# A change to a kernel

A Trainium2 kernel in raw Bass. Each change is traced through the code before it is run; then its result is given, and at the end why.

## The kernel

This version passes the check below. Parts that the changes do not touch are left out, as marked.

~~~python
from contextlib import ExitStack
import concourse.bass as bass
from concourse import mybir
ALU = mybir.AluOpType
ACT = mybir.ActivationFunctionType
F32 = mybir.dt.float32
F32R = mybir.dt.float32r
AX_X = mybir.AxisListType.X
P = 128
TILES = 4
BLOCK = P * TILES
LN_EPS = 1e-5
# ... lines 13 to 24 left out
def value(n):
    return n.register * n.mul + n.off if isinstance(n, Affine) else n
class Blk:
# ... lines 28 to 36 left out
    def turn(self):
        return self.b * (self.per_batch // 2) + self.j // 2
    def plus(self, k):
        j = self.j + k
        b = self.b + j // self.per_batch if not 0 <= j < self.per_batch else self.b
        if isinstance(b, int) and b >= self.batches:
            return None
        return Blk(b, j % self.per_batch, self.batches, self.per_batch)
class Flag:
    def __init__(self, sem, per, ahead=0):
        self.sem, self.per, self.ahead = sem, per, ahead
    def at(self, n, k=None):
        return value((n + self.ahead) * self.per + (self.per if k is None else k))
    def grant(self, eng):
        eng.sem_inc(self.sem, self.ahead * self.per)
def settle(eng, paces):
    eng.sem_inc(paces[eng.engine])
def loop_blocks(eng, batches, per_batch, body):
    with eng.Fori(0, batches - 1, 1) as b:
        for j in range(per_batch):
            own = Affine(eng.snap(b + (j + 1)), 1, -(j + 1))
            body(Blk(own, j, batches, per_batch))
    for j in range(per_batch):
        body(Blk(batches - 1, j, batches, per_batch))
# ... lines 61 to 63 left out
    def sb(self, name, shape, dt=F32):
        return self.stack.enter_context(self.nc.sbuf_tensor(self.prefix + name, shape, dt))
# ... lines 66 to 69 left out
    def flag(self, name, per, ahead=0):
        return Flag(self.sem(name), per, ahead)
def rows(dram, blk, width):
    return dram[bass.ds(value(blk.s * BLOCK), BLOCK), :].rearrange("(t p) c -> p t c", p=P)
def product(eng, out, pairs, begin=True, end=True):
    n = 3 * len(pairs)
    i = 0
    for (ah, al), (bh, bl) in pairs:
        for a, b in ((ah, bl), (ah, bh), (al, bh)):
            last = eng.matmul(out, a, b, start=(begin and i == 0), stop=(end and i == n - 1))
            i += 1
    return last
def stage1(nc, t, d):
    B, NB, C = d["B"], d["NB"], d["C"]
    H = 8
    with ExitStack() as st:
# ... lines 86 to 95 left out
        negmur = c.sb("negmur", [P, 2, TILES])
        hT_hi = c.sb("hT_hi", [P, 2, BLOCK], F32R)
# ... lines 98 to 104 stand in the diff
        wq_hi = c.sb("wq_hi", [P, 2, C], F32R)
        wq_lo = c.sb("wq_lo", [P, 2, C], F32R)
        wm = c.sb("wm", [P, 2, C])
        w1 = c.sb("w1", [P, 2, 2 * C])
# ... lines 109 to 113 left out
        gT = c.sb("gT", [P, 2, C])
# ... lines 115 to 117 left out
        gw_st_hi = c.sb("gw_st_hi", [P, 2, 2 * C], F32R)
        gw_st_lo = c.sb("gw_st_lo", [P, 2, 2 * C], F32R)
# ... lines 120 to 125 left out
        qp = [c.ps(f"qp{i}", [P, 2, C]) for i in range(2)]
        kvp = [c.ps(f"kvp{i}", [P, 2, C]) for i in range(2)]
        misc = [c.ps(f"misc{i}", [P, 2 * C]) for i in range(2)]
# ... lines 129 to 131 left out
        x_in = [c.flag(f"x_in{i}", 16) for i in range(2)]
# ... lines 133 to 143 left out
        h_ready = c.flag("h_ready", TILES)
        base_ready = c.flag("base_ready", TILES)
        base_out = [c.flag(f"base_out{i}", 16) for i in range(2)]
        transposed = c.flag("transposed", 2)
        hi_ready = c.flag("hi_ready", 2)
        lo_ready = c.flag("lo_ready", 2)
        q_done = c.flag("q_done", 2)
        neg_ready = c.flag("neg_ready", 2)
        q_copied = c.flag("q_copied", 2)
        exp_ready = c.flag("exp_ready", 2)
# ... lines 154 to 160 stand in the diff
        g_done = c.flag("g_done", 1)
        gT_done = c.flag("gT_done", 1)
        gT_copied = c.flag("gT_copied", 1)
        gw_done = c.flag("gw_done", 2)
        fold_hi = c.flag("fold_hi", 3)
        fold_lo = c.flag("fold_lo", 3, ahead=1)
        fold_out = c.flag("fold_out", 16 * 5, ahead=1)
        x2d, feat2d, base2d = t["x2d"], t["feat"], t["base"]
        paces = {e.engine: c.sem(f"pace_{k}") for k, e in enumerate((nc.sync, nc.gpsimd, nc.vector))}
        with nc.Block() as block:
            @block.sync
            def _(sp):
# ... lines 173 to 177 left out
                for k in (0, 1):
                    blk = first.plus(k)
                    sp.dma_start(x[:, blk.par, :, :], rows(x2d, blk, C)).then_inc(x_in[blk.par].sem, 16)
# ... lines 181 to 183 left out
                sp.dma_start(w1[:, :, :], t["W1"].rearrange("(h p) n -> p h n", p=P)).then_inc(small_in, 16)
                sp.dma_start(w2_raw[:, :, :], t["W2"].rearrange("(h p) n -> p h n", p=P)).then_inc(small_in, 16)
                E, D = d["E"], d["D"]
                for k, name in enumerate(("Wqe", "Wke", "Wve")):
                    for half in range(2):
                        dst = w_raw[:, half * E * 3 * D:(half + 1) * E * 3 * D].rearrange("p (e n) -> p e n", e=E)
                        sp.dma_start(dst[:, :, k * D:(k + 1) * D],
# ... lines 191 to 209 stand in the diff
                        sp.wait_ge(fold_hi.sem, fold_hi.at(blk.b))
                        settle(sp, paces)
                        sp.wait_ge(fold_lo.sem, fold_lo.at(blk.b))
                        settle(sp, paces)
# ... lines 214 to 217 left out
                        sp.dma_start(t["gw_hi"][r, :], gw_st_hi[:, :, :].bitcast(F32).rearrange("p h n -> p (h n)")).then_inc(fold_out.sem, 16)
                        sp.dma_start(t["gw_lo"][r, :], gw_st_lo[:, :, :].bitcast(F32).rearrange("p h n -> p (h n)")).then_inc(fold_out.sem, 16)
                loop_blocks(sp, B, NB, body)
                turns = B * NB // 2
                for par in range(2):
                    sp.wait_ge(base_out[par].sem, base_out[par].at(turns - 1))
                    sp.wait_ge(feat_out[par].sem, feat_out[par].at(turns - 1))
                sp.wait_ge(fold_out.sem, fold_out.at(B - 1))
                settle(sp, paces)
            @block.gpsimd
            def _(pool):
                summed.grant(pool)
# ... lines 230 to 238 left out
                for k in range(4):
                    pool.wait_ge(consts, 7 + k)
# ... lines 241 to 246 stand in the diff
                    pool.tensor_scalar(negmu[:, p, :], mv[:, p, :, 0], -1.0, None, ALU.mult).then_inc(pool_small.sem, 1)
                    pool.wait_ge(pool_small.sem, pool_small.at(blk.s, 1))
                    pool.tensor_tensor(rstd[:, p, :], ve[:, p, :], t["minus_half"][:, 0:TILES], ALU.pow).then_inc(pool_small.sem, 1)
                    pool.wait_ge(pool_small.sem, pool_small.at(blk.s, 3))
                    settle(pool, paces)
                    pool.tensor_scalar(rstd1[:, p, :], rstd[:, p, :], 1.0, None, ALU.add).then_inc(pool_small.sem, 1)
                    pool.tensor_tensor(negmur[:, p, :], negmu[:, p, :], rstd[:, p, :], ALU.mult).then_inc(pool_small.sem, 1)
                first = Blk(0, 0, B, NB)
                pool.wait_ge(consts, 11)
                row_scales(first)
                row_scales(first.plus(1))
                pool.wait_ge(gate_dve, 2)
                pool.tensor_tensor(simn[:, 1, :], simn[:, 0, :], t["half"][:, 0:8], ALU.pow).then_inc(gate_pool, 1)
                pool.wait_ge(gate_pool, 1)
                pool.tensor_scalar(simn[:, 0, :], simn[:, 1, :], NORM_EPS, None, ALU.max).then_inc(gate_pool, 1)
                pool.wait_ge(gate_pool, 2)
                pool.tensor_tensor(simn[:, 2, :], simn[:, 0, :], t["minus_one"][:, 0:8], ALU.pow).then_inc(gate_pool, 1)
                pool.wait_ge(gate_act, 1)
# ... lines 265 to 278 stand in the diff
                        cols = bass.ds(value(blk.s * n), n)
                        pool.tensor_copy(hi[:, cols], raw[:, cols]).then_inc(w_split.sem, 1)
                        parts.append((raw[:, cols], hi[:, cols], lo[:, cols]))
# ... lines 282 to 295 stand in the diff
                fold_lo.grant(dve)
# ... lines 297 to 300 left out
                def moments(blk):
                    p = blk.par
                    dve.wait_ge(x_in[p].sem, x_in[p].at(blk.turn))
                    for i in range(TILES):
                        dve.bn_stats(stats[:, p, i, :], x[:, p, i, :]).then_inc(st_ready.sem, 1)
                    dve.wait_ge(st_ready.sem, st_ready.at(blk.s))
                    settle(dve, paces)
                    for i in range(TILES):
                        dve.bn_aggr(mv[:, p, i, :], stats[:, p, i, :]).then_inc(mv_ready.sem, 1)
# ... lines 310 to 315 stand in the diff
                def split_low(blk):
                    for half in range(2):
# ... lines 318 to 331 stand in the diff
                moments(first.plus(1))
                normalise(first)
                normalise(first.plus(1))
# ... lines 335 to 339 left out
                dve.tensor_copy(simn[:, 0, :], misc[0][:, 0:8]).then_inc(gate_dve, 1)
# ... lines 341 to 348 left out
                split_low(first)
# ... lines 350 to 378 stand in the diff
            def _(act):
                def split_high(blk):
# ... lines 381 to 393 stand in the diff
                def residual(blk):
# ... lines 395 to 400 stand in the diff
                act.wait_ge(small_in, 16 * 5)
# ... lines 402 to 418 stand in the diff
                        act.activation(ks_st[:, :], misc[0][:, 0:C], ACT.Copy).then_inc(ks_copied.sem, 1)
                        act.wait_ge(g_done.sem, g_done.at(blk.b))
# ... lines 421 to 441 stand in the diff
                        cols = slice(i * P, (i + 1) * P)
                        last = product(pe, qp[i // 2][:, i % 2, :],
                                       [((hT_hi[:, hf, cols], hT_lo[:, hf, cols]), (wq_hi[:, hf, :], wq_lo[:, hf, :]))
                                        for hf in range(2)])
                        if i % 2:
                            last.then_inc(q_done.sem, 1)
# ... lines 448 to 450 left out
                for half in range(2):
                    last = pe.matmul(misc[0][:, 0:8], ones[:, :], simsq[:, half, :], start=(half == 0), stop=(half == 1))
# ... lines 453 to 479 stand in the diff
                    pe.wait_ge(kv_masked.sem, kv_masked.at(blk.b))
                    for half in range(2):
                        last = pe.matmul(misc[1][:, half * C:(half + 1) * C], kvT[:, half, :], wm[:, half, :], start=True, stop=True)
                    last.then_inc(g_done.sem, 1)
                    for nh in range(2):
                        for half in range(2):
# ... lines 486 to 497 stand in the diff
    W3 = 3 * D
    CH = TILES * E
    with ExitStack() as st:
        c = Ctx(nc, st, "b_")
        feat = c.sb("feat", [P, 2, TILES, C])
# ... lines 503 to 537 left out
        before = c.sb("before", [P, E, E])
# ... lines 539 to 554 left out
        F = [c.ps(f"F{i}", [P, BLOCK]) for i in range(4)]
# ... lines 556 to 607 left out
        first = Blk(0, 0, B, NB)
# ... lines 609 to 613 left out
        paces = {e.engine: c.sem(f"pace_{k}") for k, e in enumerate((nc.sync, nc.gpsimd, nc.vector))}
        with nc.Block() as block:
            @block.sync
            def _(sp):
                for g in (*x1_out, *route_out, *v_out, *qk_out):
                    g.grant(sp)
                def load_feat(blk):
                    sp.dma_start(feat[:, blk.par, :, :], rows(t["feat"], blk, C)).then_inc(feat_in[blk.par].sem, 16)
                def load_base(blk):
                    sp.dma_start(base[:, blk.par, :, :], rows(t["base"], blk, C)).then_inc(base_in[blk.par].sem, 16)
# ... lines 624 to 635 left out
                load_feat(first.plus(1))
                load_base(first.plus(1))
                for dst, name in ((g1b, "g1"), (g2b, "g2"), (b1b, "b1"), (b2b, "b2")):
                    sp.dma_start(dst[:, :], t[name].partition_broadcast(P)).then_inc(setup_in, 16)
                def body(blk):
                    nxt, after = blk.plus(1), blk.plus(2)
                    if after is not None:
                        sp.wait_ge(fz_ready.sem, fz_ready.at(blk.s))
                        settle(sp, paces)
                        load_feat(after)
                        sp.wait_ge(res_ready.sem, res_ready.at(blk.s))
                        settle(sp, paces)
                        load_base(after)
                    if blk.j == NB - 2 and after is not None:
                        sp.wait_ge(prod_ready.sem, prod_ready.at(nxt.s))
                        settle(sp, paces)
                        load_ksum(after.b)
                        sp.wait_ge(hid_done.sem, hid_done.at(nxt.s))
                        settle(sp, paces)
                        load_fold(after.b)
                    sp.wait_ge(v_lo_ready.sem, v_lo_ready.at(blk.s))
                    settle(sp, paces)
                    sp.dma_start(rows(t["v_hi"], blk, D), v_hi[:, blk.par, :, :].bitcast(F32)).then_inc(v_out[blk.par].sem, 16)
                    sp.dma_start(rows(t["v_lo"], blk, D), v_lo[:, blk.par, :, :].bitcast(F32)).then_inc(v_out[blk.par].sem, 16)
                    cols = bass.ds(value(blk.s * BLOCK), BLOCK)
                    for name, src, ready in (("T_hi", qk_hi, qk_hi_ready), ("T_lo", qk_lo, qk_lo_ready)):
                        sp.wait_ge(ready.sem, ready.at(blk.s))
                        settle(sp, paces)
                        for i, w in enumerate("qk"):
                            sp.dma_start(t[w + name][:, cols], src[:, blk.par, i, :].bitcast(F32)).then_inc(qk_out[blk.par].sem, 16)
                    if nxt is not None:
                        store_front(nxt)
                def store_front(blk):
                    sp.wait_ge(x1_steps.sem, x1_steps.at(blk.s))
                    settle(sp, paces)
                    sp.dma_start(rows(t["x1"], blk, C), x1[:, blk.par, :, :]).then_inc(x1_out[blk.par].sem, 16)
                    sp.wait_ge(route_ready.sem, route_ready.at(blk.s))
                    settle(sp, paces)
                    sp.dma_start(rows(t["route"], blk, E), route[:, blk.par, :, :]).then_inc(route_out[blk.par].sem, 16)
                store_front(first)
                loop_blocks(sp, B, NB, body)
                for par in range(2):
                    for g in (x1_out, route_out, v_out, qk_out):
                        sp.wait_ge(g[par].sem, g[par].at(turns - 1))
                        settle(sp, paces)
            @block.gpsimd
            def _(pool):
                v_lo_ready.grant(pool)
                route_ready.grant(pool)
                pool.memset(before[:, :, :], 1.0).then_inc(setup, 1)
                pool.wait_ge(setup, 1)
                pool.affine_select(out=before[:, :, :], in_=before[:, :, :], compare_op=ALU.is_gt, fill=0.0, base=0,
                                   pattern=[[1, E], [-1, E]], channel_multiplier=0).then_inc(setup, 1)
                pool.wait_ge(setup, 2)
                pool.tensor_scalar(notbefore[:, :, :], before[:, :, :], -1.0, 1.0, ALU.mult, ALU.add).then_inc(setup, 1)
                pool.wait_ge(setup_in, 64)
                pool.tensor_tensor(b12[:, :], b1b[:, :], b2b[:, :], ALU.add).then_inc(setup, 1)
                pool.wait_ge(setup, 4)
                def ksum_product(blk):
                    pool.wait_ge(feat_in[blk.par].sem, feat_in[blk.par].at(blk.turn))
# ... lines 696 to 700 left out
                def normalise_feat(blk):
                    pool.wait_ge(den_ready.sem, den_ready.at(blk.s))
                    settle(pool, paces)
                    pool.tensor_scalar(den[:, 1, :], den[:, 0, :], ATTN_EPS, None, ALU.add).then_inc(z_steps.sem, 1)
# ... lines 705 to 710 left out
                def residual(blk):
                    pool.wait_ge(base_in[blk.par].sem, base_in[blk.par].at(blk.turn))
                    pool.wait_ge(x1_out[blk.par].sem, x1_out[blk.par].at(blk.turn - 1))
                    pool.tensor_tensor(x1[:, blk.par, :, :], base[:, blk.par, :, :],
                                       b12[:, :].unsqueeze(1).to_broadcast([P, TILES, C]), ALU.add).then_inc(res_ready.sem, 1)
                def rstds(blk, n):
                    pool.wait_ge(mv_ready.sem, mv_ready.at(blk.s, (n + 1) * TILES))
                    settle(pool, paces)
                    pool.tensor_scalar(ve[:, n, :], mv[:, n, :, 1], LN_EPS, None, ALU.add).then_inc(rstd_steps.sem, 1)
# ... lines 720 to 729 left out
                    pool.tensor_tensor(nrm[:, 1, :], nrm[:, 0, :], t["half"][:, 0:TILES], ALU.pow).then_inc(rn_steps.sem, 1)
# ... lines 731 to 737 left out
                def routing(blk):
# ... lines 739 to 743 left out
                    pool.tensor_tensor(halves[:, :, 0:4], expo[:, 1, :, 0:4], expo[:, 1, :, 4:8], ALU.add).then_inc(route_steps.sem, 1)
                    pool.wait_ge(route_steps.sem, route_steps.at(blk.s, 2))
                    pool.tensor_tensor(halves[:, :, 4:6], halves[:, :, 0:2], halves[:, :, 2:4], ALU.add).then_inc(route_steps.sem, 1)
                    pool.wait_ge(route_steps.sem, route_steps.at(blk.s, 3))
                    pool.tensor_tensor(total[:, 0, :], halves[:, :, 4], halves[:, :, 5], ALU.add).then_inc(route_steps.sem, 1)
# ... lines 749 to 751 left out
                    pool.wait_ge(route_out[p].sem, route_out[p].at(blk.turn - 1))
                    pool.tensor_tensor(route[:, p, :, :], expo[:, 1, :, :],
                                       total[:, 1, :].unsqueeze(2).to_broadcast([P, TILES, E]), ALU.mult).then_inc(route_ready.sem, 1)
                def v_low(blk, i):
                    p = blk.par
                    if i == 0:
                        pool.wait_ge(v_out[p].sem, v_out[p].at(blk.turn - 1))
# ... lines 759 to 770 left out
                def body(blk):
                    nxt, after = blk.plus(1), blk.plus(2)
# ... lines 773 to 789 left out
            def _(act):
                def f_high(blk):
                    for half in range(2):
                        act.wait_ge(f_transposed.sem, f_transposed.at(blk.s, half + 1))
                        act.activation(fT_hi[:, half, :], F[half][:, :], ACT.Copy).then_inc(f_hi.sem, 1)
# ... lines 795 to 803 left out
                def h2_high(blk):
                    for half in range(2):
                        act.wait_ge(h2_transposed.sem, h2_transposed.at(blk.s, half + 1))
                        act.activation(h2T_hi[:, blk.par, half, :], F[2 + half][:, :], ACT.Copy).then_inc(h2_hi.sem, 1)
# ... lines 808 to 827 left out
                def body(blk):
                    nxt, after = blk.plus(1), blk.plus(2)
                    if nxt is not None:
                        for k in range(4):
                            hidden_high(nxt, k)
                        normalise_x1(nxt)
                    v_high(blk, 0)
                    v_high(blk, 1)
                    if nxt is not None:
                        h2_high(nxt)
                        gate_exp(nxt)
                    v_high(blk, 2)
                    v_high(blk, 3)
                    if after is not None:
                        f_high(after)
                    qk_high(blk)
                loop_blocks(act, B, NB, body)
            @block.vector
            def _(dve):
# ... lines 847 to 858 left out
                def moments(blk, n, i):
                    if n == 0:
                        dve.wait_ge(msg_done.sem, msg_done.at(blk.s, i // 2 + 1))
                    elif n == 1:
                        dve.wait_ge(mlp_done.sem, mlp_done.at(blk.s, i // 2 + 1))
                    else:
                        dve.wait_ge(x1_steps.sem, x1_steps.at(blk.s, TILES + i + 1))
                    src = (msg[i], mlp[i], x1[:, blk.par, i, :])[n]
                    dve.bn_stats(stats[:, n, i, :], src).then_inc(st_ready.sem, 1)
# ... lines 868 to 1005 left out
                def body(blk):
                    nxt, after = blk.plus(1), blk.plus(2)
                    for k in range(CH):
                        if nxt is not None:
                            front(nxt, k)
                        if k == 20 and after is not None:
                            denominators(after)
                        combine(blk, k)
                    if after is not None:
                        f_low(after, 0)
                        f_low(after, 1)
                    dve.wait_ge(qk_out[blk.par].sem, qk_out[blk.par].at(blk.turn - 1))
                    qk_low(blk)
                loop_blocks(dve, B, NB, body)
            @block.tensor
            def _(pe):
# ... lines 1022 to 1025 left out
                def f_transpose(blk):
# ... lines 1027 to 1029 left out
                    for half in range(2):
                        for i in range(TILES):
                            last = pe.transpose(F[half][:, i * P:(i + 1) * P], fz[:, i, half * P:(half + 1) * P], ident[:, :])
                        last.then_inc(f_transposed.sem, 1)
                def message(blk):
                    pe.wait_ge(f_lo.sem, f_lo.at(blk.s))
                    pe.wait_ge(fold_in.sem, fold_in.at(blk.b))
                    for i in range(TILES):
                        cols = slice(i * P, (i + 1) * P)
                        last = product(pe, F[2 + i // 2][:, (i % 2) * C:(i % 2 + 1) * C],
# ... lines 1040 to 1048 left out
                def mlp(blk, bank):
                    pe.wait_ge(h_lo.sem, h_lo.at(blk.s))
                    for i in (2 * bank, 2 * bank + 1):
                        cols = slice(i * P, (i + 1) * P)
                        last = product(pe, F[bank][:, (i % 2) * C:(i % 2 + 1) * C],
                                       [(split(hid_hi, hid_lo, k, cols), split(t["w2_hi"], t["w2_lo"], k)) for k in range(4)])
                    last.then_inc(mlp_done.sem, 1)
                def h2_transpose(blk):
                    for half in range(2):
                        for i in range(TILES):
                            pe.wait_ge(h2_ready.sem, h2_ready.at(blk.s, i + 1))
                            last = pe.transpose(F[2 + half][:, i * P:(i + 1) * P], h2[:, i, half * P:(half + 1) * P], ident[:, :])
                        last.then_inc(h2_transposed.sem, 1)
                def gate(blk):
                    pe.wait_ge(h2_lo.sem, h2_lo.at(blk.s))
                    for i in range(TILES):
                        cols = slice(i * P, (i + 1) * P)
                        last = product(pe, F[i // 2][:, (i % 2) * C:(i % 2 + 1) * C],
# ... lines 1067 to 1078 left out
                def qk_transpose(blk):
                    for i in range(TILES):
                        pe.wait_ge(combined.sem, combined.at(blk.s, last_of_tile(i) + 1))
                        for k in range(2):
                            last = pe.transpose(F[2 + k][:, i * P:(i + 1) * P], acc[:, i, k * D:(k + 1) * D], ident[:, :])
# ... lines 1084 to 1102 left out
                def body(blk):
                    nxt, after = blk.plus(1), blk.plus(2)
                    for k in range(CH):
                        if nxt is not None:
                            front(nxt, k)
                        expert(blk, k)
                    if after is not None:
                        f_transpose(after)
                    qk_transpose(blk)
                loop_blocks(pe, B, NB, body)
class Tally:
    def __init__(self, sem, counts, ahead=0):
        self.sem, self.counts, self.ahead = sem, counts, ahead
    def at(self, blk, k=None):
        within = sum(self.counts[:blk.j]) + (self.counts[blk.j] if k is None else k)
        return value((blk.b + self.ahead) * sum(self.counts) + within)
    def grant(self, eng):
        eng.sem_inc(self.sem, self.ahead * sum(self.counts))
def stage3(nc, t, d):
    B, NB, C, E, D = d["B"], d["NB"], d["C"], d["E"], d["D"]
# ... lines 1123 to 1125 left out
    OUTS = TILES * GROUPS
# ... lines 1127 to 1147 left out
        for at, e in enumerate(own):
# ... lines 1149 to 1168 left out
        for at, e in enumerate(order):
# ... lines 1170 to 1176 left out
    with ExitStack() as st:
# ... lines 1178 to 1202 left out
        T_BANKS = [*T, Y[1]]
# ... lines 1204 to 1226 left out
        summed = c.flag("summed", OUTS, ahead=1)
# ... lines 1228 to 1230 left out
        first = Blk(0, 0, B, NB)
# ... lines 1232 to 1234 left out
        paces = {e.engine: c.sem(f"pace_{k}") for k, e in enumerate((nc.sync, nc.gpsimd, nc.vector))}
# ... lines 1236 to 1298 left out
                def body(blk):
                    p = blk.par
                    pool.wait_ge(rsum_ready.sem, rsum_ready.at(blk.s))
                    pool.tensor_tensor(rsum[:, 1, :], rsum[:, 0, :], t["minus_one"][:, 0:TILES], ALU.pow).then_inc(rinv_ready.sem, 1)
                    pool.wait_ge(rinv_ready.sem, rinv_ready.at(blk.s))
                    pool.wait_ge(x1_in[p].sem, x1_in[p].at(blk.turn))
                    pool.wait_ge(summed.sem, summed.at(blk.s - 1))
                    pool.tensor_tensor(weight[:, p, :, :], route[:, p, :, :],
                                       rsum[:, 1, :].unsqueeze(2).to_broadcast([P, TILES, E]), ALU.mult).then_inc(weight_ready.sem, 1)
                    for q in range(OUTS):
                        i = tile_group(q // 2 * 2 + 1)[0]
                        pool.wait_ge(scaled.sem, scaled.at(blk.s, q + 1))
                        pool.wait_ge(added.sem, added.at(blk.s, q))
                        pool.tensor_tensor(x1[:, p, i, :], x1[:, p, i, :], term[:, q % 4, :], ALU.add).then_inc(added.sem, 1)
# ... lines 1313 to 1340 left out
                def body(blk):
                    nxt = blk.plus(1)
                    for what, k in events_act(blk, nxt):
                        if what == "X":
                            exponentials(nxt, k)
                        if what == "O" and k % 2 == 1:
                            project(blk, k)
                        if what == "T":
                            lo = max(0, k - (counts[blk.j] - TILES)) * P
                            act.wait_ge(p_transposed.sem, p_transposed.at(blk, k + 1))
                            act.wait_ge(pv_done.sem, pv_done.at(blk, max(0, k - 2)))
                            act.activation(pT_hi[:, k % 3, lo:], T_BANKS[k % 3][:, lo:], ACT.Copy).then_inc(p_hi.sem, 1)
                        if what == "V" and k == counts[blk.j] - 1:
                            act.wait_ge(pv_done.sem, pv_done.at(blk))
                            act.activation(oT_hi[:, :], Y[0][:, :], ACT.Copy).then_inc(o_hi.sem, 1)
# ... lines 1356 to 1394 left out
                def body(blk):
                    nxt = blk.plus(1)
                    row_sums(blk)
                    for what, k in events(blk, nxt):
                        if what == "S":
                            scores(nxt, k)
                        if what == "T":
                            lo = max(0, k - (counts[blk.j] - TILES)) * P
                            dve.wait_ge(p_hi.sem, p_hi.at(blk, k + 1))
                            dve.tensor_tensor(pT_lo[:, k % 3, lo:], T_BANKS[k % 3][:, lo:], pT_hi[:, k % 3, lo:].bitcast(F32),
                                              ALU.subtract).then_inc(p_lo.sem, 1)
                        if what == "V" and k == counts[blk.j] - 1:
                            dve.wait_ge(o_hi.sem, o_hi.at(blk.s))
                            dve.tensor_tensor(oT_lo[:, :], Y[0][:, :], oT_hi[:, :].bitcast(F32), ALU.subtract).then_inc(o_lo.sem, 1)
                        if what == "O" and k % 2 == 0:
                            project(blk, k)
# ... lines 1411 to 1464 left out
                def body(blk):
                    nxt = blk.plus(1)
                    for what, k in events(blk, nxt):
                        if what == "S":
                            scores(nxt, k)
                        if what == "T":
                            transpose(blk, k)
                        if what == "V":
                            values(blk, k)
                        if what == "O":
                            project(blk, k)
# ... lines 1476 to 1480 left out
    N, C = d["B"] * d["NB"] * BLOCK, d["C"]
# ... lines 1482 to 1497 left out
        t["half"] = c.sb("half", [P, 32])
# ... lines 1499 to 1532 left out
~~~

## The check

Each version is built for the chip and then run in the instruction-level simulator with its race detector on. The run must end, and the outputs must be finite and agree with the reference within bounds. A version can fail by a data race, a semaphore race, a deadlock, NaN or inf, wrong values, a read of memory that it has not written, or a refusal by the build. The simulator fills memory that was never written with NaN and refuses most reads of bytes that still belong to an earlier tile. The race detector takes semaphore waits and drains, with what follows from them, as order. Queue order serves between TensorE's matmuls and transposes, except in the row-tile case below; on another engine it does not order a compute instruction's write after an earlier compute instruction's read, whatever the distance. It also counts as data races, when nothing orders them, two engines on one PSUM bank and 32-partition quadrant, reads included; two matmuls from different row tiles of one tiling mode into one bank and quadrant; and two Pool instructions in which different Q7 cores both read or both write the same 16 partitions, the cores being counted from each operand's start partition. A wait on an engine's compute instruction covers its earlier compute instructions. Most reads of SBUF or PSUM bytes last written under another tensor's name are refused, padding included.

## Change 1, to the kernel above

~~~diff
--- before.py
+++ after.py
@@ -98,7 +98,7 @@
         hT_lo = c.sb("hT_lo", [P, 2, BLOCK], F32R)
         negpart = c.sb("negpart", [P, 2, 2, C])
         expneg = c.sb("expneg", [P, 2, 2, C])
-        q = c.sb("q", [P, TILES, C])
+        q = c.sb("q", [P, 2, TILES, C])
         feat = c.sb("feat", [P, 2, TILES, C])
         fsum = c.sb("fsum", [P, TILES, C])
         wq_raw = c.sb("wq_raw", [P, 2, C])
@@ -154,7 +154,7 @@
         feat_ready = c.flag("feat_ready", 2)
         feat_out = [c.flag(f"feat_out{i}", 16, ahead=1) for i in range(2)]
         summed = c.flag("summed", 1, ahead=1)
-        kv_done = c.flag("kv_done", 1)
+        kv_read = c.flag("kv_read", 1)
         kv_masked = c.flag("kv_masked", 2)
         ks_done = c.flag("ks_done", 1, ahead=1)
         ks_copied = c.flag("ks_copied", 1)
@@ -191,19 +191,34 @@
                                      t[name][:, half * P:(half + 1) * P, :].rearrange("e p n -> p e n")).then_inc(raw_in, 16)
                 sp.dma_start(w_raw[:, 6 * E * D:].rearrange("p (e n) -> p e n", e=E),
                              t["Woe"].rearrange("e p n -> p e n")).then_inc(raw_in, 16)
-                def body(blk):
-                    after = blk.plus(2)
-                    if after is not None:
-                        sp.wait_ge(h_ready.sem, h_ready.at(blk.s))
-                        sp.wait_ge(base_ready.sem, base_ready.at(blk.s))
-                        settle(sp, paces)
-                        sp.dma_start(x[:, blk.par, :, :], rows(x2d, after, C)).then_inc(x_in[blk.par].sem, 16)
+                def load_x(blk):
+                    before = blk.plus(-2)
+                    sp.wait_ge(h_ready.sem, h_ready.at(before.s))
+                    settle(sp, paces)
+                    sp.wait_ge(base_ready.sem, base_ready.at(before.s))
+                    settle(sp, paces)
+                    sp.dma_start(x[:, blk.par, :, :], rows(x2d, blk, C)).then_inc(x_in[blk.par].sem, 16)
+                def store_base(blk):
                     sp.wait_ge(base_ready.sem, base_ready.at(blk.s))
                     settle(sp, paces)
                     sp.dma_start(rows(base2d, blk, C), base[:, blk.par, :, :]).then_inc(base_out[blk.par].sem, 16)
+                def store_feat(blk):
                     sp.wait_ge(feat_ready.sem, feat_ready.at(blk.s))
                     settle(sp, paces)
                     sp.dma_start(rows(feat2d, blk, C), feat[:, blk.par, :, :]).then_inc(feat_out[blk.par].sem, 16)
+                for k in (0, 1):
+                    store_base(first.plus(k))
+                    load_x(first.plus(k + 2))
+                store_base(first.plus(2))
+                store_feat(first)
+                store_feat(first.plus(1))
+                def body(blk):
+                    if blk.plus(4) is not None:
+                        load_x(blk.plus(4))
+                    if blk.plus(3) is not None:
+                        store_base(blk.plus(3))
+                    if blk.plus(2) is not None:
+                        store_feat(blk.plus(2))
                     if blk.j == NB - 1:
                         sp.wait_ge(ks_copied.sem, ks_copied.at(blk.b))
                         settle(sp, paces)
@@ -241,6 +256,9 @@
                     pool.memset(headmask[32 * k:32 * k + 32, 32 * k:32 * k + 32], 1.0).then_inc(consts, 1)
                 def row_scales(blk):
                     p = blk.par
+                    if not (isinstance(blk.s, int) and blk.s < 2):
+                        pool.wait_ge(h_ready.sem, h_ready.at(blk.s - 2))
+                        pool.wait_ge(base_ready.sem, base_ready.at(blk.s - 2))
                     pool.wait_ge(mv_ready.sem, mv_ready.at(blk.s))
                     settle(pool, paces)
                     pool.tensor_scalar(ve[:, p, :], mv[:, p, :, 1], LN_EPS, None, ALU.add).then_inc(pool_small.sem, 1)
@@ -265,14 +283,20 @@
                 pool.tensor_scalar(gates[:, 0, :], gates[:, 1, :], 1.0, None, ALU.add).then_inc(gate_pool, 1)
                 pool.wait_ge(gate_pool, 4)
                 pool.tensor_tensor(t["sig"][:, :], gates[:, 0, :], t["minus_one"][:, 0:8], ALU.pow).then_inc(gate_pool, 1)
+                row_scales(first.plus(2))
                 pool.wait_ge(raw_in, 16 * 7)
                 wqkv_raw, wo_raw = w_raw[:, 0:6 * d["E"] * d["D"]], w_raw[:, 6 * d["E"] * d["D"]:]
                 def body(blk):
-                    after = blk.plus(2)
-                    if after is not None:
-                        pool.wait_ge(h_ready.sem, h_ready.at(blk.s))
-                        pool.wait_ge(base_ready.sem, base_ready.at(blk.s))
-                        row_scales(after)
+                    if blk.plus(3) is not None:
+                        row_scales(blk.plus(3))
+                    pool.wait_ge(feat_ready.sem, feat_ready.at(blk.s))
+                    if blk.j == 0:
+                        pool.wait_ge(ks_done.sem, ks_done.at(blk.b - 1))
+                        settle(pool, paces)
+                        pool.tensor_copy(fsum[:, :, :], feat[:, blk.par, :, :]).then_inc(summed.sem, 1)
+                    else:
+                        pool.wait_ge(summed.sem, summed.at(blk.s - 1))
+                        pool.tensor_tensor(fsum[:, :, :], fsum[:, :, :], feat[:, blk.par, :, :], ALU.add).then_inc(summed.sem, 1)
                     parts = []
                     for raw, hi, lo in ((wqkv_raw, t["wqkv_hi"], t["wqkv_lo"]), (wo_raw, t["wo_hi"], t["wo_lo"])):
                         n = raw.shape[1] // (B * NB)
@@ -282,14 +306,6 @@
                     for k, (raw, hi, lo) in enumerate(parts):
                         pool.wait_ge(w_split.sem, w_split.at(blk.s, k + 1))
                         pool.tensor_tensor(lo, raw, hi.bitcast(F32), ALU.subtract).then_inc(w_split.sem, 1)
-                    pool.wait_ge(feat_ready.sem, feat_ready.at(blk.s))
-                    if blk.j == 0:
-                        pool.wait_ge(ks_done.sem, ks_done.at(blk.b - 1))
-                        settle(pool, paces)
-                        pool.tensor_copy(fsum[:, :, :], feat[:, blk.par, :, :]).then_inc(summed.sem, 1)
-                    else:
-                        pool.wait_ge(summed.sem, summed.at(blk.s - 1))
-                        pool.tensor_tensor(fsum[:, :, :], fsum[:, :, :], feat[:, blk.par, :, :], ALU.add).then_inc(summed.sem, 1)
                 loop_blocks(pool, B, NB, body)
             @block.vector
             def _(dve):
@@ -310,6 +326,8 @@
                 def normalise(blk):
                     p = blk.par
                     dve.wait_ge(pool_small.sem, pool_small.at(blk.s))
+                    if not (isinstance(blk.s, int) and blk.s < 2):
+                        dve.wait_ge(transposed.sem, transposed.at(blk.s - 2))
                     for i in range(TILES):
                         dve.tensor_scalar(h[:, p, i, :], x[:, p, i, :], mv[:, p, i, 0:1], rstd[:, p, i:i + 1],
                                           ALU.subtract, ALU.mult).then_inc(h_ready.sem, 1)
@@ -318,14 +336,15 @@
                         dve.wait_ge(hi_ready.sem, hi_ready.at(blk.s, half + 1))
                         dve.tensor_tensor(hT_lo[:, half, :], trp[half][:, :], hT_hi[:, half, :].bitcast(F32),
                                           ALU.subtract).then_inc(lo_ready.sem, 1)
-                def features(blk, slot_waits=True):
-                    if slot_waits:
+                def features(blk):
+                    if not (isinstance(blk.s, int) and blk.s < 2):
                         dve.wait_ge(feat_out[blk.par].sem, feat_out[blk.par].at(blk.turn - 1))
                         dve.wait_ge(summed.sem, summed.at(blk.s - 2))
+                        dve.wait_ge(kv_read.sem, kv_read.at(blk.s - 2))
                     for bank in range(2):
                         dve.wait_ge(exp_ready.sem, exp_ready.at(blk.s, bank + 1))
                         dve.scalar_tensor_tensor(out=feat[:, blk.par, 2 * bank:2 * bank + 2, :],
-                                                 in0=q[:, 2 * bank:2 * bank + 2, :], scalar=0.0,
+                                                 in0=q[:, blk.par, 2 * bank:2 * bank + 2, :], scalar=0.0,
                                                  in1=expneg[:, bank, :, :], op0=ALU.max, op1=ALU.add).then_inc(feat_ready.sem, 1)
                 first = Blk(0, 0, B, NB)
                 moments(first)
@@ -350,29 +369,34 @@
                 dve.tensor_copy(t["w2_hi"][:, :, :], w2_raw[:, :, :]).then_inc(w2_split, 1)
                 dve.wait_ge(w2_split, 2)
                 dve.tensor_tensor(t["w2_lo"][:, :, :], w2_raw[:, :, :], t["w2_hi"][:, :, :].bitcast(F32), ALU.subtract).then_inc(w2_split, 1)
-                features(first, slot_waits=False)
+                features(first)
+                moments(first.plus(2))
+                split_low(first.plus(1))
+                normalise(first.plus(2))
+                features(first.plus(1))
                 def body(blk):
-                    nxt, after = blk.plus(1), blk.plus(2)
-                    if nxt is not None:
-                        split_low(nxt)
+                    after, coming = blk.plus(2), blk.plus(3)
+                    if coming is not None:
+                        moments(coming)
                     if after is not None:
-                        moments(after)
-                    if nxt is not None:
-                        features(nxt)
-                    if after is not None:
-                        dve.wait_ge(transposed.sem, transposed.at(blk.s))
-                        normalise(after)
+                        split_low(after)
                     if blk.j == NB - 1:
-                        dve.wait_ge(kv_done.sem, kv_done.at(blk.b))
+                        dve.wait_ge(kv_read.sem, kv_read.at(blk.s))
                         for half in range(2):
                             dve.tensor_tensor(kvT[:, half, :], kvp[half][:, 0, half * P:(half + 1) * P], headmask[:, :],
                                               ALU.mult).then_inc(kv_masked.sem, 1)
+                    if coming is not None:
+                        normalise(coming)
+                    if blk.j == NB - 1:
                         dve.wait_ge(fold_out.sem, fold_out.at(blk.b - 1))
                         dve.wait_ge(fold_hi.sem, fold_hi.at(blk.b, 1))
                         dve.tensor_tensor(g_st_lo[:, :], misc[1][:, :], g_st_hi[:, :].bitcast(F32), ALU.subtract).then_inc(fold_lo.sem, 1)
-                        for half, bank in enumerate((misc[0][:, :], kvp[1][:, :, :].rearrange("p a n -> p (a n)"))):
+                    if after is not None:
+                        features(after)
+                    if blk.j == NB - 1:
+                        for half in range(2):
                             dve.wait_ge(fold_hi.sem, fold_hi.at(blk.b, 2 + half))
-                            dve.tensor_tensor(gw_st_lo[:, half, :], bank, gw_st_hi[:, half, :].bitcast(F32),
+                            dve.tensor_tensor(gw_st_lo[:, half, :], misc[half][:, :], gw_st_hi[:, half, :].bitcast(F32),
                                               ALU.subtract).then_inc(fold_lo.sem, 1)
                 loop_blocks(dve, B, NB, body)
             @block.scalar
@@ -381,13 +405,15 @@
                     for half in range(2):
                         act.wait_ge(transposed.sem, transposed.at(blk.s, half + 1))
                         act.activation(hT_hi[:, half, :], trp[half][:, :], ACT.Copy).then_inc(hi_ready.sem, 1)
-                def exps(blk, slot_waits=True):
+                def exps(blk):
                     for bank in range(2):
                         act.wait_ge(q_done.sem, q_done.at(blk.s, bank + 1))
-                        if slot_waits:
+                        if bank == 0 and not (isinstance(blk.s, int) and blk.s < 2):
+                            act.wait_ge(kv_read.sem, kv_read.at(blk.s - 2))
+                        if not (isinstance(blk.s, int) and blk.s == 0):
                             act.wait_ge(feat_ready.sem, feat_ready.at(blk.s - 1, bank + 1))
                         act.activation(negpart[:, bank, :, :], qp[bank][:, :, :], ACT.Relu, scale=-1.0).then_inc(neg_ready.sem, 1)
-                        act.activation(q[:, 2 * bank:2 * bank + 2, :], qp[bank][:, :, :], ACT.Copy).then_inc(q_copied.sem, 1)
+                        act.activation(q[:, blk.par, 2 * bank:2 * bank + 2, :], qp[bank][:, :, :], ACT.Copy).then_inc(q_copied.sem, 1)
                         act.wait_ge(neg_ready.sem, neg_ready.at(blk.s, bank + 1))
                         act.wait_ge(q_copied.sem, q_copied.at(blk.s, bank + 1))
                         act.activation(expneg[:, bank, :, :], negpart[:, bank, :, :], ACT.Exp, scale=-1.0).then_inc(exp_ready.sem, 1)
@@ -395,6 +421,8 @@
                     p = blk.par
                     act.wait_ge(pool_small.sem, pool_small.at(blk.s))
                     act.wait_ge(x_in[p].sem, x_in[p].at(blk.turn))
+                    if not (isinstance(blk.s, int) and blk.s < 2):
+                        act.wait_ge(base_out[p].sem, base_out[p].at(blk.turn - 1))
                     for i in range(TILES):
                         act.activation(base[:, p, i, :], x[:, p, i, :], ACT.Identity, scale=rstd1[:, p, i:i + 1],
                                        bias=negmur[:, p, i:i + 1]).then_inc(base_ready.sem, 1)
@@ -402,17 +430,16 @@
                 act.activation(gates[:, 1, :], gates[:, 0, :], ACT.Exp, scale=-1.0).then_inc(gate_act, 1)
                 first = Blk(0, 0, B, NB)
                 split_high(first)
-                exps(first, slot_waits=False)
+                exps(first)
                 residual(first)
+                split_high(first.plus(1))
+                exps(first.plus(1))
                 residual(first.plus(1))
+                residual(first.plus(2))
                 def body(blk):
-                    nxt, after = blk.plus(1), blk.plus(2)
-                    if nxt is not None:
-                        split_high(nxt)
-                        exps(nxt)
+                    after = blk.plus(2)
                     if after is not None:
-                        act.wait_ge(base_out[blk.par].sem, base_out[blk.par].at(blk.turn))
-                        residual(after)
+                        split_high(after)
                     if blk.j == NB - 1:
                         act.wait_ge(fold_out.sem, fold_out.at(blk.b - 1))
                         act.wait_ge(ks_done.sem, ks_done.at(blk.b))
@@ -421,21 +448,30 @@
                         act.activation(g_st_hi[:, :], misc[1][:, :], ACT.Copy).then_inc(fold_hi.sem, 1)
                         act.wait_ge(gT_done.sem, gT_done.at(blk.b))
                         act.activation(gT[:, :, :], kvp[0][:, :, :], ACT.Copy).then_inc(gT_copied.sem, 1)
-                        for half, bank in enumerate((misc[0][:, :], kvp[1][:, :, :].rearrange("p a n -> p (a n)"))):
+                    if after is not None:
+                        exps(after)
+                    if blk.j == NB - 1:
+                        for half in range(2):
                             act.wait_ge(gw_done.sem, gw_done.at(blk.b, half + 1))
-                            act.activation(gw_st_hi[:, half, :], bank, ACT.Copy).then_inc(fold_hi.sem, 1)
+                            act.activation(gw_st_hi[:, half, :], misc[half][:, :], ACT.Copy).then_inc(fold_hi.sem, 1)
+                    if blk.plus(3) is not None:
+                        residual(blk.plus(3))
                 loop_blocks(act, B, NB, body)
             @block.tensor
             def _(pe):
                 ks_done.grant(pe)
                 ident = t["ident"]
                 def transposes(blk):
+                    if not (isinstance(blk.s, int) and blk.s == 0):
+                        pe.wait_ge(lo_ready.sem, lo_ready.at(blk.s - 1))
                     for half in range(2):
                         for i in range(TILES):
                             pe.wait_ge(h_ready.sem, h_ready.at(blk.s, i + 1))
                             last = pe.transpose(trp[half][:, i * P:(i + 1) * P], h[:, blk.par, i, half * P:(half + 1) * P], ident[:, :])
                         last.then_inc(transposed.sem, 1)
                 def project_q(blk):
+                    if not (isinstance(blk.s, int) and blk.s == 0):
+                        pe.wait_ge(exp_ready.sem, exp_ready.at(blk.s - 1))
                     for half in range(2):
                         pe.wait_ge(lo_ready.sem, lo_ready.at(blk.s, half + 1))
                     for i in range(TILES):
@@ -453,27 +489,18 @@
                 last.then_inc(gate_pe, 1)
                 transposes(first)
                 project_q(first)
-                def body(blk):
-                    nxt = blk.plus(1)
-                    if nxt is not None:
-                        pe.wait_ge(lo_ready.sem, lo_ready.at(blk.s))
-                        transposes(nxt)
-                    if blk.j == 0:
-                        pe.wait_ge(fold_lo.sem, fold_lo.at(blk.b - 1))
-                    for i in range(TILES):
+                transposes(first.plus(1))
+                project_q(first.plus(1))
+                def values_keys(blk, tiles):
+                    for i in tiles:
                         pe.wait_ge(feat_ready.sem, feat_ready.at(blk.s, i // 2 + 1))
                         for half in range(2):
-                            last = pe.matmul(kvp[half][:, 0, :], q[:, i, half * P:(half + 1) * P], feat[:, blk.par, i, :],
+                            last = pe.matmul(kvp[half][:, 0, :], q[:, blk.par, i, half * P:(half + 1) * P], feat[:, blk.par, i, :],
                                              start=(blk.j == 0 and i == 0), stop=(blk.j == NB - 1 and i == TILES - 1))
-                    if blk.j == NB - 1:
-                        last.then_inc(kv_done.sem, 1)
-                    if nxt is not None:
-                        pe.wait_ge(exp_ready.sem, exp_ready.at(blk.s))
-                        project_q(nxt)
-                    if blk.j == NB - 1:
-                        fold(blk)
+                    return last
                 def fold(blk):
                     pe.wait_ge(summed.sem, summed.at(blk.s))
+                    pe.wait_ge(fold_lo.sem, fold_lo.at(blk.b - 1))
                     for i in range(TILES):
                         last = pe.matmul(misc[0][:, 0:C], ones[:, :], fsum[:, i, :], start=(i == 0), stop=(i == TILES - 1))
                     last.then_inc(ks_done.sem, 1)
@@ -486,12 +513,28 @@
                             last = pe.matmul(kvp[0][:, nh, half * P:(half + 1) * P], wm[:, half, nh * P:(nh + 1) * P],
                                              kvT[:, half, :], start=True, stop=True)
                     last.then_inc(gT_done.sem, 1)
+                def fold_hidden(blk):
                     pe.wait_ge(gT_copied.sem, gT_copied.at(blk.b))
                     pe.wait_ge(ks_copied.sem, ks_copied.at(blk.b))
-                    for half, bank in enumerate((misc[0][:, :], kvp[1][:, :, :].rearrange("p a n -> p (a n)"))):
+                    pe.wait_ge(fold_lo.sem, fold_lo.at(blk.b, 1))
+                    for half in range(2):
                         for nh in range(2):
-                            last = pe.matmul(bank, gT[:, nh, half * P:(half + 1) * P], w1[:, nh, :], start=(nh == 0), stop=(nh == 1))
+                            last = pe.matmul(misc[half][:, :], gT[:, nh, half * P:(half + 1) * P], w1[:, nh, :],
+                                             start=(nh == 0), stop=(nh == 1))
                         last.then_inc(gw_done.sem, 1)
+                def body(blk):
+                    after = blk.plus(2)
+                    values_keys(blk, (0, 1))
+                    if after is not None:
+                        transposes(after)
+                    last = values_keys(blk, (2, 3))
+                    last.then_inc(kv_read.sem, 1)
+                    if blk.j == NB - 1:
+                        fold(blk)
+                    if after is not None:
+                        project_q(after)
+                    if blk.j == NB - 1:
+                        fold_hidden(blk)
                 loop_blocks(pe, B, NB, body)
 def stage2(nc, t, d):
     B, NB, C, E, D = d["B"], d["NB"], d["C"], d["E"], d["D"]
~~~

### Trace

1. The diff, in order.
 - `q` gains a parity slot: 4 KiB more per partition if C is 256.
 - `kv_done` becomes `kv_read`, per 1.
 - sync: `load_x`, `store_base`, `store_feat`; blocks 2 and 3 of x load in the prologue, body(s) handles x s+4, base s+3, feat s+2.
 - gpsimd: `row_scales` takes its own waits and runs at s+3; the `fsum` block moves before the weight split.
 - vector: `normalise` and `features` get guarded waits; body(s) does moments s+3, split_low s+2, normalise s+3, features s+2; the hidden fold reads `misc[half]`.
 - scalar: `exps` uses `q[:, blk.par]`; body(s) does split_high s+2, exps s+2, residual s+3.
 - tensor: waits move into `transposes` and `project_q`; `values_keys` is cut in two; `fold` is split, and `fold_hidden` writes `misc[0]` and `misc[1]`.

2. Indices. `plus(-2)` from block 2 gives b 0, j 0; from j=0 of b+1 with NB=4 it gives `-2 // 4 = -1`, so b, j=2. Does `plus(4)` run past the tensor in the loop? The loop covers b up to B-2, and j+4 is at most NB+3, so b+1 is enough for NB of 4 or more. The value of NB is not printed. In the peeled batch b is an int and `plus(4)` returns None at the end. The guards `isinstance(blk.s, int) and blk.s < 2` skip waits only for prologue blocks; symbolic blocks are at least 2.

3. x, stats and mv. `load_x(s+4)` overwrites the slot of s+2 after `h_ready.at(s+2)` and `base_ready.at(s+2)`, which cover the moments, normalise and residual readers. Moments(s+3) rewrites `mv` and `stats` of s+1: can this cross a read by normalise(s+1) or gpsimd? The vector engine waits `x_in` for s+3, issued after `h_ready.at(s+1)`; normalise(s+1) itself had waited for all of `pool_small` of s+1. Ordered. `x_in` is unambiguous too: the next load on a parity follows both engines' waits on the previous one.

4. rstd, negmu, negmur, rstd1. Row_scales(s+3) waits h_ready and base_ready of s+1, the last readers on vector and scalar. Those readers waited for the full `pool_small` count, which also orders gpsimd's own earlier reads. `ve` and `negmu` are covered by the same chain.

5. h and trp. Normalise(s+3) overwrites h of s+1 after `transposed.at(blk.s - 2)`. Transposes(s+2) overwrites trp after `lo_ready` of s+1; split_low follows `hi_ready`, so both readers are done.

6. hT. Split_high(s+2) rewrites `hT_hi`, read by project_q(s+1) on TensorE and by split_low(s+1). It waits `transposed` of s+2; on TensorE that transpose comes after project_q(s+1), and the Trainium skill's tensor engine page says matmuls complete in program order. That transpose also waited lo_ready(s+1). `hT_lo` follows through hi_ready. Closed.

7. qp, negpart, expneg, q. Project_q(s+2) waits `exp_ready` of s+1, later than both scalar reads of qp. Exps(s+2) bank k waits `feat_ready.at(blk.s - 1, bank+1)`: features(s+1) has read expneg, and it had waited for the exp that read negpart. This matters because scalar queue order does not protect a write after a read. The new q slot of s has readers values_keys(s), closed by `kv_read.at(blk.s - 2)`, and features(s), earlier on vector than the feat_ready(s+1) just waited for. Bank 1 omits kv_read but follows bank 0's wait. Block 1 takes the unused slot 1.

8. feat and fsum. Features(s+2) waits the store, `summed` of s and `kv_read` of s. With `summed` ahead=1, block 2 waits for 2: the grant and block 0's sum. `feat_out` for block 2 waits for 32: the grant and one DMA. The moved fsum block keeps feat_ready, ks_done(b-1) and summed(s-1); the copy at j=0 follows the fold's matmuls, which read the complete sum. The weight split keeps its own waits.

9. base. Residual(s+3) waits `base_out.at(blk.turn - 1)`, the store of s+1. Block 2 waits for 16, met by store_base(0). The next store on a parity follows that wait, so counts do not mix.

10. Fold banks. `kvp` is read by the vector engine after kv_read(s); `fold` waits `kv_masked` before writing gT into `kvp[0]`. Does the next batch's `start=True` overwrite `kvp[0]` under the scalar copy? `fold_hidden` waits `gT_copied` and precedes the next values_keys on TensorE. `kvp[1]` is no longer used for the hidden product.
 `misc[1]` holds g: scalar reads it (fold_hi 1), then vector (fold_lo 1). `fold_hidden` waits `fold_lo.at(blk.b, 1)`: 4 for b=0, that is the grant of 3 plus one. `misc[0]` holds ks, released by `ks_copied`. In the next batch `fold` waits `fold_lo.at(b)` in full, 6 for batch 0, before touching misc. The vector reads of misc[half] follow fold_hi 2+half, so scalar is by then on the other bank at most. Shapes agree: 512 fp32 per bank. gT is rewritten only after scalar waited gw_done itself; kvT only after a later kv_read.

11. Deadlock, prologue. Is there a cycle among x(2), base(0) and exps? Features(0), then moments(2), needs load_x(2), which needs store_base(0) and base_ready(0): residual(0) follows exps(0), which needs only project_q(0). Split_high(1) needs transposes(1), whose lo_ready(0) is earlier on vector. Split_low(1) follows, then project_q(1) and exps(1). Normalise(2) needs row_scales(2): h_ready(0), base_ready(0), mv_ready(2), all available, with the gates before it finished early. Residual(2) and store_base(2) then go; store_feat(0) and (1) follow. No cycle.

12. Deadlock, fold at s with j=NB-1. Vector: moments(s+3) needs x from sync body(s-1), whose load is first there. Split_low(s+2) needs transposes(s+2), which stand before the fold. kvT frees `fold`; g_done frees g_st_hi and then g_st_lo; gT_done frees the gT copy. Project_q(s+2) follows fold, exps(s+2) follow gT, features(s+2) follow g_st_lo. `fold_hidden` needs gT_copied and fold_lo 1, both earlier than exps and features on their queues. Scalar's gw copies and residual(s+3) follow, then sync's store_base(s+3), store_feat(s+2) and the fold stores. `summed.at(s)` needs row_scales(s+3), already fed. Sync's late arrival delays load_x(s+5), needed first in vector body(s+2). No cycle.

13. Operands stay on legal engines: gpsimd touches SBUF only, matmuls write PSUM. kv_read replaces a semaphore. The space total cannot be formed, as many allocations are left out; growth is 4 KiB.

14. Weighing. No fault appears in the printed lines. The riskiest new access is the gw product into `misc[1]`, still read for g; `pe.wait_ge(fold_lo.sem, fold_lo.at(blk.b, 1))` closes it. Residual doubt lies in space and in the unseen NB. The forecast is a pass.

Verdict before the run: it passes the check (chance of passing: 85 in 100).

### Result

The version passed the check.

## Why change 1 passed

A near version deadlocked:

~~~text
DeadlockException: Deadlock detected!
simulate(): machine quiescent with 10 timeline(s) still parked — deadlock:
  Core 0: ACT waits for PE, PE waits for DVE, DVE waits for PL, PL waits for ACT.
  The program has branches, so an instruction said to be still to come may never run.
  Core 0: ACT is stuck at I-1143 (Activation, kernel.py:414): a_q_done (Sem123) is 0 and must be >= 1. PE I-1515 (Matmult, kernel.py:79) would add 1, but comes 12 instructions after I-1503, where PE is stuck; 15 more instructions would add to it.
[cut]
~~~

From that version to this one:

~~~diff
--- before.py
+++ after.py
@@ -272,6 +272,6 @@
                 first = Blk(0, 0, B, NB)
                 pool.wait_ge(consts, 11)
-                for k in range(3):
-                    row_scales(first.plus(k))
+                row_scales(first)
+                row_scales(first.plus(1))
                 pool.wait_ge(gate_dve, 2)
                 pool.tensor_tensor(simn[:, 1, :], simn[:, 0, :], t["half"][:, 0:8], ALU.pow).then_inc(gate_pool, 1)
@@ -284,4 +284,5 @@
                 pool.wait_ge(gate_pool, 4)
                 pool.tensor_tensor(t["sig"][:, :], gates[:, 0, :], t["minus_one"][:, 0:8], ALU.pow).then_inc(gate_pool, 1)
+                row_scales(first.plus(2))
                 pool.wait_ge(raw_in, 16 * 7)
                 wqkv_raw, wo_raw = w_raw[:, 0:6 * d["E"] * d["D"]], w_raw[:, 6 * d["E"] * d["D"]:]
~~~

The weakest place is the new prologue call `row_scales(first.plus(2))` on gpsimd. For block 2 its guard emits `pool.wait_ge(base_ready.sem, base_ready.at(blk.s - 2))`. That needs scalar's `residual(first)`, which stands behind `exps(first)`, which needs `project_q(first)`, which needs `lo_ready` from vector's `split_low(first)`. Vector reaches that only after the gate setup that it shares with gpsimd.

The passing version puts the call after the `t["sig"]` instruction, so gpsimd issues all its gate work, whose only printed wait on scalar is `gate_act`, before it waits for scalar's `residual(first)`.

The near version ran `for k in range(3): row_scales(first.plus(k))` ahead of `pool.wait_ge(gate_dve, 2)`. Its message fits the ring: ACT stuck on `a_q_done`, 0 where 1 is needed; PE waits for DVE (likely `lo_ready`); DVE waits for PL (likely a `gate_pool` wait among the left-out lines ahead of `split_low(first)`); PL waits for ACT (likely `base_ready`). Scalar's gate `Exp` is preceded in the printed code by `act.wait_ge(small_in, 16 * 5)`, so scalar can be past it and stuck in `exps`.

The deciding rule comes from the message and the code: a queue stopped at a wait does not reach its later increments.

On a chip. No chip run of this version is shown, and a pass in the simulator leaves that open.

The trace in hindsight. The forecast was right. Step 11 decided it: it walks the prologue ring and says row_scales(2) has "the gates before it finished early", which is the order the near version lacked. That clause is short: the vector lines between the `simn` copy and `split_low(first)` are left out, and the trace neither named vector's dependence on gpsimd there nor said that the lines are missing. Step 14 named the `misc[1]` write as riskiest; step 10's count of 4 for it recounts correctly, as do 2, 32, 16 and 6. The result settles the doubts over `NB` and space for this build.

To carry over. When prologue work is moved ahead on one engine, follow every wait it brings back through the other queues, and check that none depends on an increment which the same engine issues later.
